# A change to a kernel

A Trainium2 kernel in raw Bass. Each change is traced through the code before it is run; then its result is given, and at the end why.

## The inputs

From the reference program:

~~~python
kernel_name = 'mk_decoder_preln_d1_seqx_r4_a5c9f9'
~~~

The reference program's inputs, by name, type and shape:

~~~text
x: float32 [16, 256, 256]
ctx_1024: float32 [16, 256, 256]
L0_attn_w_qkv: float32 [256, 768]
L0_attn_w_out: float32 [256, 256]
L0_attn_b_out: float32 [256]
L0_xattn_ln_media_w: float32 [256]
L0_xattn_ln_media_b: float32 [256]
L0_xattn_ln_lat_w: float32 [256]
L0_xattn_ln_lat_b: float32 [256]
L0_xattn_Wq: float32 [256, 512]
L0_xattn_Wk: float32 [256, 512]
L0_xattn_Wv: float32 [256, 512]
L0_xattn_Wout: float32 [512, 256]
L0_ffn_Wm: float32 [256, 256]
L0_ffn_bm: float32 [256]
L0_ffn_expert_emb: float32 [32, 16]
L0_ffn_W1: float32 [16, 32, 128]
L0_ffn_b1: float32 [16, 128]
L0_ffn_W2: float32 [16, 128, 32]
L0_ffn_b2: float32 [16, 32]
L0_ffn_Wo: float32 [256, 256]
L0_ffn_bo: float32 [256]
~~~

## The kernel

This version passes the check below. Parts that the changes do not touch are left out, as marked.

~~~python
from contextlib import ExitStack
import numpy as np
import concourse.bass as bass
from concourse import mybir
F32 = mybir.dt.float32
F16 = mybir.dt.float16
ALU = mybir.AluOpType
ACT = mybir.ActivationFunctionType
AX = mybir.AxisListType.X
P = 128
B, S, D = 16, 256, 256
TILES = B * S // P
# ... lines 13 to 18 left out
HF, HD, E, I = 8, 32, 16, 128
CH = 512
# ... lines 21 to 24 left out
        self.sem, self.credit = sem, credit
    def at(self, n):
        return n + self.credit
class Env:
# ... lines 29 to 35 left out
    def sb(self, name, shape, dt=F32):
        return self.ctx.enter_context(self.nc.sbuf_tensor(f"{self.name}_{name}", shape, dt))
    def psum(self, name, banks=1):
        shape = [P, 512] if banks == 1 else [P, banks, 512]
        return self.ctx.enter_context(self.nc.psum_tensor(f"{self.name}_ps_{name}", shape, F32))
    def sem(self, name, credit=0):
        return Count(self.ctx.enter_context(self.nc.semaphore(f"{self.name}_{name}")), credit)
    def block(self):
        return self.ctx.enter_context(self.nc.Block())
def ln_statistics(nc, dve, env, x, n, mean_var, done, at=0):
# ... lines 46 to 51 left out
def refine_rsqrt(nc, dve, rstd, var, tmp, step, at):
    nc.vector.reciprocal(rstd, rstd).then_inc(step.sem, 1)
    dve.wait_ge(step.sem, at + 1)
    nc.vector.tensor_tensor(tmp, rstd, rstd, ALU.mult).then_inc(step.sem, 1)
    dve.wait_ge(step.sem, at + 2)
    nc.vector.tensor_tensor(tmp, tmp, var, ALU.mult).then_inc(step.sem, 1)
    dve.wait_ge(step.sem, at + 3)
    nc.vector.tensor_scalar(tmp, tmp, -0.5, 1.5, ALU.mult, ALU.add).then_inc(step.sem, 1)
    dve.wait_ge(step.sem, at + 4)
    nc.vector.tensor_tensor(rstd, rstd, tmp, ALU.mult).then_inc(step.sem, 1)
    dve.wait_ge(step.sem, at + 5)
    return at + 5
W_SCALE = 256.0
A_SCALE = 16.0
PROJECTED = 1.0 / (A_SCALE * W_SCALE)
Q_SCALE = K_SCALE = 16.0
S_SCALE = DH1 ** -0.5 / (Q_SCALE * K_SCALE)
def self_attention(nc, X, C, ident, x_raw, c_raw, qk_parts, x_in, context, ident_in, w_qkv, w_out, b_out, rope):
    PAIRS = H1 // 2
    HP = PAIRS // 2
    with Env(nc, "p1") as env:
        wf = env.sb("wf", [P, 2, 5 * D])
        wh = env.sb("wh", [P, 2, 5 * D], F16)
        wl = env.sb("wl", [P, 2, 5 * D], F16)
# ... lines 76 to 83 left out
        xh = env.sb("xh", [P, 2, S], F16)
        xl = env.sb("xl", [P, 2, S], F16)
        rt = env.sb("rt", [P, 2, 2 * S])
        qkf = env.sb("qkf", [P, 2, S])
        parts = env.sb("parts", [P, 2, 2, S], F16)
        qs = env.sb("qs", [96, PAIRS, S], F16)
        ks = env.sb("ks", [96, PAIRS, 2, S], F16)
# ... lines 91 to 98 left out
        on = env.sb("on", [P, QT, D])
# ... lines 100 to 106 left out
        x_first, x_loaded, w_loaded = env.sem("x_first"), env.sem("x_loaded"), env.sem("w_loaded")
# ... lines 108 to 148 left out
        def _(sp):
            sp.sem_inc(stored.sem, stored.credit)
            xv = x_in.rearrange("b (t p) d -> p (b t) d", p=P)
            sp.dma_start(X[:, 0:FIRST, :], xv[:, 0:FIRST, :]).then_inc(x_first.sem, 16)
            sp.dma_start(wf[:, :, 0:3 * D], w_qkv.rearrange("(k p) n -> p k n", p=P)).then_inc(wf_loaded.sem, 16)
            sp.dma_start(ident[:], ident_in).then_inc(w_loaded.sem, 16)
            sp.dma_start(cs[:], rope).then_inc(w_loaded.sem, 16)
            for n in range(FIRST, TILES, FIRST):
                sp.dma_start(X[:, n:n + FIRST, :], xv[:, n:n + FIRST, :]).then_inc(x_loaded.sem, 16)
            sp.dma_start(wout[:], w_out.rearrange("(k p) n -> p k n", p=P)).then_inc(w_loaded.sem, 16)
            for t in range(QT):
                sp.dma_start(bout[:, t, :], b_out.rearrange("(a n) -> a n", a=1).broadcast_to([P, D])
                             ).then_inc(w_loaded.sem, 16)
# ... lines 162 to 165 left out
            def stack(b, n):
                half = n // 2
                pairs = slice(HP * half, HP * half + HP)
# ... lines 169 to 184 left out
        def _(dve):
# ... lines 186 to 190 left out
            def statistics(tiles, at, step_at):
                first, n = tiles.start, len(tiles)
                ln_statistics(nc, dve, env, lambda t: X[:, first + t, :], n, mv[:, first:first + n], stats, at)
                dve.wait_ge(stats.sem, at + 2 * n)
                own = slice(first, first + n)
# ... lines 196 to 199 left out
            for half in range(2):
                for k in range(2):
                    src = wf[:, k, 0:2 * D].rearrange("p (h j) -> p h j", j=DH1)
                    dst = wf[:, k, 3 * D:].rearrange("p (h j) -> p h j", j=DH1)
                    nc.vector.tensor_copy(dst[:, :, 8 * half:8 * half + 8],
# ... lines 205 to 207 left out
            def split_weights():
                dve.wait_ge(wh_ready.sem, 1)
                nc.vector.scalar_tensor_tensor(wl[:].rearrange("p k n -> p (k n)"), wf[:].rearrange("p k n -> p (k n)"),
                                               W_SCALE, wh[:].rearrange("p k n -> p (k n)"), ALU.mult, ALU.subtract
                                               ).then_inc(wl_ready.sem, 1)
            def later_stats(b):
                for t in range(QT):
                    nc.vector.bn_stats(x_raw[:, bass.ds(QT * b + t, 1), :].rearrange("p a s -> p (a s)"),
                                       X[:, bass.ds(QT * b + t, 1), :].rearrange("p a d -> p (a d)"))
# ... lines 217 to 220 left out
            def normalise(b):
                if not isinstance(b, int) or b > 0:
                    dve.wait_ge(xnT_ps.sem, xnT_ps.at(b))
                for t in range(QT):
                    nc.vector.tensor_scalar(xn[:, t, :], X[:, bass.ds(QT * b + t, 1), :].rearrange("p a d -> p (a d)"),
                                            mv[:, bass.ds(QT * b + t, 1), 0:1].rearrange("p a d -> p (a d)"),
                                            rstd[:, bass.ds(QT * b + t, 1)],
                                            ALU.subtract, ALU.mult).then_inc(xn_ready.sem, 1)
            def rope_mul(b, n):
                dve.wait_ge(qk_ps.sem, qk_ps.at(4 * b + n + 1))
                dve.wait_ge(qk_sum.sem, qk_sum.at(4 * b + n - 1))
                nc.vector.tensor_tensor(rt[:, n % 2, :], ps_p[n % 2][:], cs[:], ALU.mult).then_inc(qk_mul.sem, 1)
            def low_x(b):
                dve.wait_ge(xh_ready.sem, xh_ready.at(b + 1))
                nc.vector.scalar_tensor_tensor(xl[:].rearrange("p k s -> p (k s)"), ps_m[:], A_SCALE,
                                               xh[:].rearrange("p k s -> p (k s)"), ALU.mult, ALU.subtract
                                               ).then_inc(xT_ready.sem, 1)
            def maxima(b, u):
                for qt in range(QT):
# ... lines 240 to 243 left out
                    nc.vector.tensor_scalar(nmax[:, u % 2, qt, :], smax[:, u % 2, qt, :], -S_SCALE, None, ALU.mult
# ... lines 245 to 251 left out
            def over_sums(b, a):
# ... lines 253 to 257 left out
                for g in range(2):
                    rows = slice(QT * 4 * g, QT * 4 * (g + 1))
                    cols = slice((2 * a + g) * 4 * DH1, (2 * a + g + 1) * 4 * DH1)
                    ins = nc.vector.tensor_tensor(
                        on[:, :, cols].rearrange("p t (h j) -> p t h j", j=DH1),
                        blocks[:, rows, 0:DH1].rearrange("p (t h) j -> p t h j", t=QT),
                        rinv[:, rows].rearrange("p (t h) -> p t h", t=QT).unsqueeze(3).broadcast_to([P, QT, 4, DH1]),
                        ALU.mult)
                ins.then_inc(on_ready.sem, 1)
            def finish(b):
# ... lines 268 to 271 left out
                nc.vector.tensor_tensor(X[:, bass.ds(QT * b, QT), :], X[:, bass.ds(QT * b, QT), :], res[:],
                                        ALU.add).then_inc(x_done.sem, 1)
            def body(b, before, more, ahead):
                for u in range(PAIRS):
# ... lines 276 to 290 left out
                    if u == 3 and ahead:
                        normalise(b + 2)
# ... lines 293 to 297 left out
            normalise(0)
            split_weights()
            low_x(0)
            dve.wait_ge(w_loaded.sem, W_ALL)
            for n in range(4):
                rope_mul(0, n)
            normalise(1)
# ... lines 305 to 334 left out
        def _(act):
# ... lines 336 to 341 left out
            nc.scalar.activation(wh[:], wf[:], ACT.Copy, scale=W_SCALE).then_inc(wh_ready.sem, 1)
            roots(slice(0, FIRST), 2 * FIRST + 1)
            act.wait_ge(filled.sem, 2)
            def high_x(b):
                act.wait_ge(xnT_ps.sem, xnT_ps.at(b + 1))
                act.wait_ge(v_ps.sem, v_ps.at(b))
                nc.scalar.activation(xh[:], ps_m[:].rearrange("p (k s) -> p k s", k=2), ACT.Copy, scale=A_SCALE
                                     ).then_inc(xh_ready.sem, 1)
            def high_part(b, n):
                act.wait_ge(qk_sum.sem, qk_sum.at(4 * b + n + 1))
                act.wait_ge(stored.sem, stored.at(16 * (4 * b + n - 1)))
                nc.scalar.activation(parts[:, n % 2, 0, :], qkf[:, n % 2, :], ACT.Copy).then_inc(hi_ready.sem, 1)
            def evacuate_v(b):
                act.wait_ge(v_ps.sem, v_ps.at(b + 1))
                act.wait_ge(o_ps.sem, o_ps.at(4 * b))
                for t in range(QT):
                    ins = nc.scalar.activation(v[:, t, :, 0:DH1],
                                               ps_p[1][:, t * D:(t + 1) * D].rearrange("p (h j) -> p h j", h=H1), ACT.Copy,
                                               scale=PROJECTED)
                ins.then_inc(v_ready.sem, 1)
            def exponentials(b, u):
                for qt in range(QT):
                    act.wait_ge(nmax_ready.sem, nmax_ready.at(16 * b + 2 * u + qt + 1))
                    act.wait_ge(pT_ps.sem, pT_ps.at(16 * b + 2 * u - 2))
                    for hh in range(2):
                        nc.scalar.activation(prob[:, u % 2, qt, hh, :], ps_s[qt][:, hh * S:(hh + 1) * S], ACT.Exp,
                                             scale=S_SCALE, bias=nmax[:, u % 2, qt, hh:hh + 1]
                                             ).then_inc(exp_done.sem, 1)
            def evacuate_pT(b, u):
# ... lines 371 to 373 left out
                nc.scalar.activation(pT[:, h % 8, :, :], ps_t[0][:].rearrange("p (k q) -> p k q", k=2),
                                     ACT.Copy).then_inc(pT_act.sem, 1)
            def evacuate_o(b, g):
                act.wait_ge(o_ps.sem, o_ps.at(4 * b + g + 1))
                act.wait_ge(o_tok.sem, o_tok.at(2 * (b - 1) + g // 2 + 1))
                nc.scalar.activation(oT[:, g, :], ps_o[:, 0:S], ACT.Copy).then_inc(oT_ready.sem, 1)
            def evacuate_onT(b):
                act.wait_ge(onT_ps.sem, onT_ps.at(b + 1))
                act.wait_ge(out_ps.sem, out_ps.at(b))
                nc.scalar.activation(onT[:], ps_m[:].rearrange("p (k s) -> p k s", k=2), ACT.Copy
# ... lines 384 to 410 left out
            roots(slice(FIRST, TILES), 2 * TILES + 2)
# ... lines 412 to 419 left out
        def _(pe):
            for c in (v_ps, s_ps, pT_ps, o_ps, o_tok, onT_ps, out_ps):
                pe.sem_inc(c.sem, c.credit)
            pe.wait_ge(w_loaded.sem, W_ALL)
            def transpose_xn(b):
                pe.wait_ge(xn_ready.sem, xn_ready.at(2 * b + 2))
                pe.wait_ge(on_ready.sem, on_ready.at(2 * b - 3))
                for t in range(QT):
                    for k in range(2):
                        ins = pe.transpose(ps_m[:, k * S + t * P:k * S + (t + 1) * P], xn[:, t, k * P:(k + 1) * P],
                                           ident[:])
# ... lines 431 to 462 left out
            def transpose_p(b, u, qt):
                pe.wait_ge(exp_done.sem, exp_done.at(32 * b + 4 * u + 2 * qt + 2))
                for hh in range(2):
# ... lines 466 to 468 left out
                    for kt in range(2):
                        ins = pe.transpose(ps_t[hh][:, kt * S + qt * P:kt * S + (qt + 1) * P],
                                           prob[:, u % 2, qt, hh, kt * P:(kt + 1) * P], ident[:])
# ... lines 472 to 485 left out
            def outputs_to_tokens(b, a):
# ... lines 487 to 491 left out
                for g in range(2):
                    for t in range(QT):
                        r = QT * g + t
                        ins = pe.transpose(ps_m[:, r * P:(r + 1) * P], oT[:, 2 * a + g, t * P:(t + 1) * P], ident[:])
                ins.then_inc(o_tok.sem, 1)
            def transpose_on(b):
                pe.wait_ge(on_ready.sem, on_ready.at(2 * b + 2))
                for t in range(QT):
                    for k in range(2):
                        ins = pe.transpose(ps_m[:, k * S + t * P:k * S + (t + 1) * P], on[:, t, k * P:(k + 1) * P],
                                           ident[:])
# ... lines 503 to 551 left out
def cross_attention(nc, X, C, ident, x_raw, c_raw, media_w, media_b, lat_w, lat_b, Wq, Wk, Wv, Wout):
# ... lines 553 to 555 left out
    with Env(nc, "p2") as env:
        wf = env.sb("wf", [P, 3, 2, INNER])
        wh = env.sb("wh", [P, 3, 2, INNER], F16)
        wl = env.sb("wl", [P, 3, 2, INNER], F16)
# ... lines 560 to 571 left out
        kvh = env.sb("kvh", [P, 2, KV], F16)
        kvl = env.sb("kvl", [P, 2, KV], F16)
        qp = env.sb("qp", [P, PAIRS, 2, S], F16)
        kp = env.sb("kp", [P, PAIRS, 2, KV], F16)
        qs = env.sb("qs", [P, H2, S], F16)
        ks = env.sb("ks", [P, H2, 2, KV], F16)
# ... lines 578 to 607 left out
        w_high, w_low = env.sem("w_high"), env.sem("w_low")
# ... lines 609 to 625 left out
        def _(sp):
# ... lines 627 to 634 left out
            def stack(b, g):
                sp.wait_ge(k_low.sem, k_low.at(4 * b + 2 * g + 2))
                for hh in range(2):
                    own = slice(DH2 * hh, DH2 * hh + DH2)
                    for r in range(2):
                        rows = slice(DH2 * r, DH2 * r + DH2)
                        to_q = qs[rows, 4 * g:4 * g + 4, :].rearrange("p (j h) s -> p h j s", h=2)[:, hh]
                        to_k = ks[rows, 4 * g:4 * g + 4, :, :].rearrange("p (j h) a s -> p h j (a s)", h=2)[:, hh]
# ... lines 643 to 649 left out
        def _(dve):
# ... lines 651 to 653 left out
            for a, raw in enumerate((c_raw, x_raw)):
# ... lines 655 to 661 left out
            nc.vector.tensor_tensor(var2[:], rstd[:, TILES:], rstd[:, TILES:], ALU.mult).then_inc(step.sem, 1)
            dve.wait_ge(step.sem, 6)
            nc.vector.tensor_tensor(var2[:], var2[:], mv[:, 1, :, 1], ALU.mult).then_inc(step.sem, 1)
# ... lines 665 to 668 left out
            nc.vector.tensor_tensor(rstd[:, TILES:], rstd[:, TILES:], rstd2[:], ALU.mult).then_inc(step.sem, 1)
            dve.wait_ge(step.sem, 14)
            def normalise(b):
                if not isinstance(b, int) or b > 0:
                    dve.wait_ge(xnT_ps.sem, xnT_ps.at(2 * b))
                for a, src in enumerate((C, X)):
                    for t in range(QT):
                        nc.vector.tensor_scalar(
                            xn[:, a, t, :], src[:, bass.ds(QT * b + t, 1), :].rearrange("p a d -> p (a d)"),
                            mv[:, a, bass.ds(QT * b + t, 1), 0:1].rearrange("p a d -> p (a d)"),
                            rstd[:, bass.ds(TILES * a + QT * b + t, 1)],
                            ALU.subtract, ALU.mult).then_inc(xn_ready.sem, 1)
            def low_parts(b, j):
                for ps, high, low, buf, psum, width, scale in (
# ... lines 683 to 685 left out
                    nc.vector.scalar_tensor_tensor(buf[:, j, 1, :], psum[:, 0:width], PROJECTED * scale, buf[:, j, 0, :],
                                                   ALU.mult, ALU.subtract).then_inc(low.sem, 1)
            def maxima(b, h):
                for qt in range(QT):
# ... lines 690 to 693 left out
                    nc.vector.tensor_scalar(nmax[:, h % 2, qt:qt + 1], smax[:, h % 2, qt:qt + 1], -S_SCALE2, None, ALU.mult
                                            ).then_inc(nmax_ready.sem, 1)
            def divide(b, h):
                for qt in range(QT):
# ... lines 698 to 700 left out
                    nc.vector.tensor_scalar(prob[:, h % 2, qt, :], prob[:, h % 2, qt, :], rinv[:, h % 2, qt:qt + 1],
                                            None, ALU.mult).then_inc(prob_ready.sem, 1)
# ... lines 703 to 707 left out
            def later_stats(b):
                for t in range(QT):
                    nc.vector.bn_stats(x_raw[:, bass.ds(QT * b + t, 1), :].rearrange("p a s -> p (a s)"),
                                       X[:, bass.ds(QT * b + t, 1), :].rearrange("p a d -> p (a d)"))
            def finish(b):
                dve.wait_ge(out_ps.sem, out_ps.at(b + 1))
                nc.vector.tensor_tensor(X[:, bass.ds(QT * b, QT), :], X[:, bass.ds(QT * b, QT), :],
                                        ps_m[:].rearrange("p (t d) -> p t d", t=QT), ALU.add).then_inc(x_done.sem, 1)
            def body(b, before, more, ahead):
                for u in range(H2):
                    maxima(b, u)
                    if u >= 1:
                        evacuate_pT(b, u - 1)
                    elif before:
                        evacuate_pT(b - 1, H2 - 1)
                    divide(b, u)
                    if ahead and u == 3:
                        normalise(b + 2)
                    if before and u == 4:
                        finish(b - 1)
                    if more and u in QK_STEPS:
                        low_parts(b + 1, QK_STEPS.index(u))
# ... lines 730 to 740 stand in the diff
            body(0, False, True, True)
            with dve.Fori(1, B - 2) as b:
                body(b, True, True, True)
            body(B - 2, True, True, False)
            body(B - 1, True, False, False)
            evacuate_pT(B - 1, H2 - 1)
            finish(B - 1)
            dve.wait_ge(x_done.sem, x_done.at(B))
            later_stats(B - 1)
        @block.gpsimd
        def _(pool):
            def low_part(b, a):
                cols = slice(a * S, (a + 1) * S)
# ... lines 754 to 760 left out
        def _(act):
# ... lines 762 to 764 left out
            for n in range(3):
                nc.scalar.activation(wh[:, n], wf[:, n], ACT.Copy, scale=W_SCALE).then_inc(w_high.sem, 1)
            nc.scalar.activation(affine_s[:], affine[:], ACT.Copy, scale=A_SCALE).then_inc(w_high.sem, 1)
# ... lines 768 to 773 left out
            def evacuate_kvT(b, a):
                act.wait_ge(xnT_ps.sem, xnT_ps.at(2 * b + a + 1))
                act.wait_ge(v_ps.sem, v_ps.at(4 * b))
                for k in range(2):
                    nc.scalar.activation(kvT[:, k, a * S:(a + 1) * S], ps_m[:, k * S:(k + 1) * S], ACT.Identity,
                                         scale=affine_s[:, a, 0, k:k + 1], bias=affine_s[:, a, 1, k:k + 1]
                                         ).then_inc(kvT_ready.sem, 1)
                act.wait_ge(kvT_ready.sem, kvT_ready.at(4 * b + 2 * a + 2))
                nc.scalar.activation(kvh[:, :, a * S:(a + 1) * S], kvT[:, :, a * S:(a + 1) * S], ACT.Copy
                                     ).then_inc(kvh_ready.sem, 1)
            def high_parts(b, j):
                for ps, high, buf, psum, width, scale in ((q_ps, q_high, qp, ps_p[0], S, Q_SCALE),
# ... lines 786 to 788 left out
                    nc.scalar.activation(buf[:, j, 0, :], psum[:, 0:width], ACT.Copy, scale=PROJECTED * scale
                                         ).then_inc(high.sem, 1)
            def evacuate_v(b, t):
                act.wait_ge(v_ps.sem, v_ps.at(4 * b + t + 1))
                act.wait_ge(o_ps.sem, o_ps.at(4 * b))
                nc.scalar.activation(v[:, t, :], ps_p[t % 2][:], ACT.Copy, scale=PROJECTED).then_inc(v_ready.sem, 1)
            def exponentials(b, h):
                for qt in range(QT):
                    act.wait_ge(nmax_ready.sem, nmax_ready.at(16 * b + 2 * h + qt + 1))
                    act.wait_ge(pT_ps.sem, pT_ps.at(16 * b + 2 * h - 2))
                    nc.scalar.activation(prob[:, h % 2, qt, :], ps_s[qt][:], ACT.Exp, scale=S_SCALE2, bias=nmax[:, h % 2, qt:qt + 1],
                                         accum_out=rsum[:, h % 2, qt:qt + 1]).then_inc(exp_done.sem, 1)
            def evacuate_pT(b, h):
                act.wait_ge(pT_ps.sem, pT_ps.at(16 * b + 2 * h + 1))
                act.wait_ge(o_ps.sem, o_ps.at(4 * b + h // 2 - 1))
                nc.scalar.activation(pT[:, h % 4, 0:2, :], ps_t[0][:].rearrange("p (k q) -> p k q", k=2),
                                     ACT.Copy).then_inc(pT_act.sem, 1)
            def evacuate_o(b, j):
                act.wait_ge(o_ps.sem, o_ps.at(4 * b + j + 1))
                act.wait_ge(out_ps.sem, out_ps.at(b))
                nc.scalar.activation(oT[:, j, :], ps_o[:, 0:S], ACT.Copy).then_inc(oT_ready.sem, 1)
# ... lines 810 to 843 left out
        def _(pe):
# ... lines 845 to 847 left out
            def transpose_xn(b, a):
# ... lines 849 to 851 left out
                for t in range(QT):
                    for k in range(2):
                        ins = pe.transpose(ps_m[:, k * S + t * P:k * S + (t + 1) * P], xn[:, a, t, k * P:(k + 1) * P],
                                           ident[:])
                ins.then_inc(xnT_ps.sem, 1)
            def project_qk(b, j):
                pairs = slice(j * P, (j + 1) * P)
# ... lines 859 to 893 left out
            def transpose_p(b, h, qt):
                pe.wait_ge(prob_ready.sem, prob_ready.at(16 * b + 2 * h + qt + 1))
                for kk in range(2):
# ... lines 897 to 899 left out
                    for k in range(2):
                        kt = 2 * kk + k
                        ins = pe.transpose(ps_t[kk][:, k * S + qt * P:k * S + (qt + 1) * P],
                                           prob[:, h % 2, qt, kt * P:(kt + 1) * P], ident[:])
# ... lines 904 to 925 left out
            def body(b, before, more):
                for u in range(H2):
# ... lines 928 to 930 left out
                            transpose_xn(b + 1, 1)
                        if u >= 1:
                            transpose_p(b, u - 1, qt)
                        elif before:
                            transpose_p(b - 1, H2 - 1, qt)
                    if u < 2:
                        project_v(b, (2 * u, 2 * u + 1))
                    if before and u == 0:
                        values(b - 1, 3)
                    if more and u == 1:
                        transpose_xn(b + 1, 0)
                    if before and u == 4:
                        project_out(b - 1)
                    if u in (3, 5, 7):
# ... lines 945 to 953 stand in the diff
            with pe.Fori(1, B - 1) as b:
                body(b, True, True)
            body(B - 1, True, False)
            for qt in range(QT):
                transpose_p(B - 1, H2 - 1, qt)
# ... lines 959 to 965 stand in the diff
    HIDDEN = HF * E
    G = CT_ * HF
    with Env(nc, "p3") as env:
        wm = env.sb("wm", [P, 2, D])
        bias = env.sb("bias", [P, 2])
        bias_s = env.sb("bias_s", [P, 2])
        emb = env.sb("emb", [P, 4 * E])
        rk = env.sb("rk", [P, E])
        mv = env.sb("mv", [P, TILES, 2])
        var = env.sb("var", [P, TILES])
        rstd = env.sb("rstd", [P, TILES])
        ntmp = env.sb("ntmp", [P, TILES])
        xn = env.sb("xn", [P, CT_, D])
        xnT = env.sb("xnT", [P, 2, CH])
        hf = env.sb("hf", [P, 2, CH])
        hs = env.sb("hs", [P, 2, CH])
        hi = env.sb("hi", [P, 2, CH], F16)
        lo = env.sb("lo", [P, 2, CH], F16)
        w = env.sb("w", [P, G, E])
        w_rest = env.sb("w_rest", [P, G, E])
        top = env.sb("top", [P, G])
        eq = env.sb("eq", [P, G, E])
        hot = env.sb("hot", [P, 2, G, E])
        den = env.sb("den", [P, G])
        gates = env.sb("gates", [P, CT_, HF * E])
# ... lines 991 to 997 stand in the diff
        bob = env.sb("bob", [P, 2, D])
        fold = env.sb("fold", [P, HD])
        hx = env.sb("hx", [K1 + 3, HF, CH], F16)
        gb = env.sb("gb", [P, 2, G4, CH])
        act_out = env.sb("act_out", [P, 8, CH])
        pr = env.sb("pr", [P, 2, G4, CH])
        half = env.sb("half", [P, 2, CH])
# ... lines 1005 to 1011 stand in the diff
        ps_e = [env.psum(f"e{i}") for i in range(2)]
        ps_y = env.psum("y")
        loaded, zeroed = env.sem("loaded"), env.sem("zeroed")
        stats, std_ready, step = env.sem("stats"), env.sem("std_ready"), env.sem("step")
        xn_ready = env.sem("xn_ready")
        xnT_ps = env.sem("xnT_ps")
        xnT_ready = env.sem("xnT_ready")
        h_ps = env.sem("h_ps", 2)
        hf_ready = env.sem("hf_ready")
        hs_ready = env.sem("hs_ready")
        hi_ready = env.sem("hi_ready")
        lo_ready = env.sem("lo_ready", 2)
        logits_ps = env.sem("logits_ps", 1)
        less_max = env.sem("less_max", 1)
        exp_done = env.sem("exp_done")
        top_step = env.sem("top_step")
        gT_ps = env.sem("gT_ps", 1)
        gT_ready = env.sem("gT_ready", 1)
# ... lines 1030 to 1036 stand in the diff
        gelu_done = env.sem("gelu_done", 4)
        e_ps = env.sem("e_ps", 2)
        pr_ready = env.sem("pr_ready", 8)
        half_ready = env.sem("half_ready")
        sum_ready = env.sem("sum_ready", 8)
        c_ps = env.sem("c_ps", 2)
        comb_ready = env.sem("comb_ready", 1)
        y_ps = env.sem("y_ps", 2)
        y_part = env.sem("y_part", 1)
        y_ready = env.sem("y_ready")
        y_stored = [env.sem(f"y_stored{i}", 16) for i in range(2)]
        block = env.block()
        LOADS = 16 * (2 + 2 + 4)
        W_LOADS = 16 * (3 + 1 + 1 + 4 + 1 + 2 + 1)
        TOP = 17
        OUT_STEPS = (15, 16, 17, 18, 20, 21, 22, 23)
        @block.sync
        def _(sp):
            sp.wait_ge(zeroed.sem, 1)
            sp.dma_start(wm[:], Wm.rearrange("(k p) n -> p k n", p=P)).then_inc(loaded.sem, 16)
            sp.dma_start(rk[:], rank).then_inc(loaded.sem, 16)
            for m in range(2):
                sp.dma_start(bias[:, m:m + 1], bm[m * P:(m + 1) * P].rearrange("(p a) -> p a", a=1)
                             ).then_inc(loaded.sem, 16)
            for j in range(4):
# ... lines 1062 to 1068 stand in the diff
                             allow_slow_non_contiguous=True).then_inc(w_loaded.sem, 16)
            sp.dma_start(wo[:], Wo.rearrange("(k p) n -> p k n", p=P)).then_inc(w_loaded.sem, 16)
            for t in range(2):
                sp.dma_start(bob[:, t, :], bo.rearrange("(a n) -> a n", a=1).broadcast_to([P, D])
                             ).then_inc(w_loaded.sem, 16)
            sp.dma_start(fold[:], fold_in).then_inc(w_loaded.sem, 16)
            def store_h(c):
                for n, (buf, ready, stored) in enumerate(((hi, hi_ready, hi_stored), (lo, lo_ready, lo_stored))):
                    sp.wait_ge(ready.sem, ready.at(2 * c + 2))
                    sp.dma_start(h_parts[n].rearrange("(m p) t -> p m t", p=P)[:, :, bass.ds(CH * c, CH)], buf[:]
                                 ).then_inc(stored.sem, 16)
            def load_h(c, h):
                for r, part in enumerate((0, 1, 0)):
                    if h == 0 and r < 2:
                        stored = (hi_stored, lo_stored)[r]
                        sp.wait_ge(stored.sem, stored.at(16 * (c + 1)))
                    sp.dma_start(hx[HD * r:HD * (r + 1), h, :],
                                 h_parts[part][HD * h:HD * (h + 1), bass.ds(CH * c, CH)]).then_inc(hx_loaded[h].sem, 16)
            def load_gates(c, h):
                sp.wait_ge(pr_ready.sem, pr_ready.at(GROUPS * c + G4 * (h - 1)))
                for j in range(4):
                    src = gates_t.rearrange("(h g j) t -> h j g t", h=HF, j=4)[h, j, :, bass.ds(CH * c, CH)]
                    sp.dma_start(gb[HD * j:HD * (j + 1), h % 2, :, :], src.unsqueeze(0).broadcast_to([HD, G4, CH])
                                 ).then_inc(gb_loaded[h % 2].sem, 16)
            ov = out.rearrange("b (t p) d -> p (b t) d", p=P)
            def store_y(c, n):
                sp.wait_ge(y_ready.sem, y_ready.at(2 * c + n + 1))
# ... lines 1096 to 1105 stand in the diff
            def body(c, before, more):
                for h in range(HF):
                    load_gates(c, h)
                    if before and h < 2:
                        load_h(c, HF - 2 + h)
                    if more and h >= 4:
                        if h == 4:
                            store_h(c + 1)
                            load_h(c + 1, 0)
                            load_h(c + 1, 1)
                        if h == HF - 1:
                            sp.wait_ge(gT_stored.sem, gT_stored.at(16 * (c + 2)))
                        load_h(c + 1, h - 2)
                    if before and h in (5, 6):
# ... lines 1120 to 1130 left out
        def _(pool):
# ... lines 1132 to 1136 left out
                    pool.wait_ge(lo_stored.sem, lo_stored.at(16 * c))
                    nc.gpsimd.tensor_tensor(lo[:, m, :], hs[:, m, :], hi[:, m, :], ALU.subtract
                                            ).then_inc(lo_ready.sem, 1)
            def add_groups(c, h):
                pool.wait_ge(pr_ready.sem, pr_ready.at(GROUPS * c + G4 * (h + 1)))
                pool.wait_ge(sum_ready.sem, sum_ready.at(8 * c + h))
                nc.gpsimd.tensor_tensor(half[:], pr[:, h % 2, 0:2, :], pr[:, h % 2, 2:4, :], ALU.add
                                        ).then_inc(half_ready.sem, 1)
                pool.wait_ge(half_ready.sem, half_ready.at(8 * c + h + 1))
                pool.wait_ge(c_ps.sem, c_ps.at(2 * c + h // 4 - 1))
                nc.gpsimd.tensor_tensor(sums[:, h, :], half[:, 0, :], half[:, 1, :], ALU.add
                                        ).then_inc(sum_ready.sem, 1)
            def body(c, more):
                for h in range(HF):
# ... lines 1151 to 1156 stand in the diff
            body(CHUNKS - 1, False)
        @block.vector
        def _(dve):
            for c in (less_max, pr_ready, comb_ready, y_part):
                dve.sem_inc(c.sem, c.credit)
            nc.vector.memset(emb[:], 0.0).then_inc(zeroed.sem, 1)
            for t in range(TILES):
                nc.vector.bn_aggr(mv[:, t, :], x_raw[:, t, :]).then_inc(stats.sem, 1)
            dve.wait_ge(stats.sem, TILES)
            nc.vector.tensor_scalar(var[:], mv[:, :, 1], EPS, None, ALU.add).then_inc(stats.sem, 1)
            dve.wait_ge(std_ready.sem, 1)
            refine_rsqrt(nc, dve, rstd[:], var[:], ntmp[:], step, 0)
            def normalise(c, tiles):
                if not isinstance(c, int) or c > 0:
                    dve.wait_ge(xnT_ps.sem, xnT_ps.at(2 * c))
                for t in tiles:
                    nc.vector.tensor_scalar(xn[:, t, :], X[:, bass.ds(CT_ * c + t, 1), :].rearrange("p a d -> p (a d)"),
                                            mv[:, bass.ds(CT_ * c + t, 1), 0:1].rearrange("p a d -> p (a d)"),
                                            rstd[:, bass.ds(CT_ * c + t, 1)],
                                            ALU.subtract, ALU.mult).then_inc(xn_ready.sem, 1)
            def wide(a):
                return a.unsqueeze(2).broadcast_to([P, G, E])
            def selected(c, n):
                dve.wait_ge(top_step.sem, top_step.at(TOP * c + n))
            def less_maximum(c):
                logits = ps_f[:].rearrange("p (g e) -> p g e", e=E)
# ... lines 1183 to 1186 left out
            def softmax(c):
# ... lines 1188 to 1192 left out
                nc.vector.tensor_tensor(w[:], w[:], wide(den[:]), ALU.mult).then_inc(top_step.sem, 1)
                selected(c, 4)
            def mark_largest(c, n):
# ... lines 1196 to 1201 left out
                nc.vector.tensor_tensor(eq[:], eq[:], rk[:].unsqueeze(1).broadcast_to([P, G, E]), ALU.mult
                                        ).then_inc(top_step.sem, 1)
                selected(c, at + 3)
            def choose(c, n):
# ... lines 1206 to 1210 left out
                if n == 0:
                    nc.vector.scalar_tensor_tensor(w_rest[:].rearrange("p g e -> p (g e)"),
                                                   hot[:, 0].rearrange("p g e -> p (g e)"), -2.0,
                                                   w[:].rearrange("p g e -> p (g e)"), ALU.mult, ALU.add
                                                   ).then_inc(top_step.sem, 1)
                    selected(c, at + 3)
            def make_gates(c):
# ... lines 1218 to 1220 left out
                nc.vector.tensor_tensor(gates[:].rearrange("p t (h e) -> p (t h) e", e=E), eq[:], w[:], ALU.mult
                                        ).then_inc(top_step.sem, 1)
                selected(c, TOP)
            def gate(c, n):
# ... lines 1225 to 1229 left out
                nc.vector.scalar_tensor_tensor(pr[:, h % 2, g, :], ps_e[n % 2][:], b2c[:, g:g + 1], gb[:, h % 2, g, :],
                                               ALU.add, ALU.mult).then_inc(pr_ready.sem, 1)
# ... lines 1232 to 1235 left out
            def finish(c, n):
# ... lines 1237 to 1241 left out
                nc.vector.tensor_tensor(y[:, n, :, :], y[:, n, :, :], X[:, bass.ds(CT_ * c + 2 * n, 2), :], ALU.add
                                        ).then_inc(y_ready.sem, 1)
            def body(c, before, more):
                for n in range(GROUPS):
                    gate(c, n)
                    if more:
                        if n == 0:
                            normalise(c + 1, range(CT_))
# ... lines 1250 to 1252 left out
                            softmax(c + 1)
                        if n in (17, 21):
                            mark_largest(c + 1, (n - 17) // 4)
                        if n in (19, 23):
                            choose(c + 1, (n - 19) // 4)
                        if n == 25:
                            make_gates(c + 1)
                    if before and n == 12:
                        evacuate_comb(c - 1, 1)
                    if before and n in (18, 23):
                        finish(c - 1, (n - 18) // 5)
                    if n == 26:
                        evacuate_comb(c, 0)
# ... lines 1266 to 1288 stand in the diff
            for n in range(2):
                mark_largest(0, n)
                choose(0, n)
            make_gates(0)
            body(0, False, True)
            with dve.Fori(1, CHUNKS - 1) as c:
                body(c, True, True)
            body(CHUNKS - 1, True, False)
            evacuate_comb(CHUNKS - 1, 1)
            for n in range(2):
                finish(CHUNKS - 1, n)
        @block.scalar
        def _(act):
            for c in (gT_ready, gT_stored, gelu_done):
                act.sem_inc(c.sem, c.credit)
            act.wait_ge(stats.sem, TILES + 1)
            nc.scalar.activation(rstd[:], var[:], ACT.Sqrt).then_inc(std_ready.sem, 1)
# ... lines 1306 to 1311 stand in the diff
                nc.scalar.activation(xnT[:, k, :], ps_f[:], ACT.Copy).then_inc(xnT_ready.sem, 1)
            def evacuate_h(c, m):
                act.wait_ge(h_ps.sem, h_ps.at(2 * c + m + 1))
                act.wait_ge(logits_ps.sem, logits_ps.at(c))
                nc.scalar.activation(hf[:, m, :], ps_f[:], ACT.Identity, bias=bias[:, m:m + 1]).then_inc(hf_ready.sem, 1)
                act.wait_ge(lo_ready.sem, lo_ready.at(2 * c))
                nc.scalar.activation(hs[:, m, :], ps_f[:], ACT.Identity, bias=bias_s[:, m:m + 1], scale=H_SCALE
                                     ).then_inc(hs_ready.sem, 1)
            def high_part(c, m):
                act.wait_ge(hs_ready.sem, hs_ready.at(2 * c + m + 1))
                act.wait_ge(hi_stored.sem, hi_stored.at(16 * c))
                nc.scalar.activation(hi[:, m, :], hs[:, m, :], ACT.Copy).then_inc(hi_ready.sem, 1)
            def exponentials(c):
                act.wait_ge(less_max.sem, less_max.at(c + 1))
                nc.scalar.activation(w[:], w[:], ACT.Exp).then_inc(exp_done.sem, 1)
            def evacuate_gates(c):
                act.wait_ge(gT_ps.sem, gT_ps.at(c + 1))
                act.wait_ge(gT_stored.sem, gT_stored.at(16 * c))
                nc.scalar.activation(gT[:], ps_f[:], ACT.Copy).then_inc(gT_ready.sem, 1)
            def store_gates(c):
                act.wait_ge(gT_ready.sem, gT_ready.at(c + 1))
                act.dma_start(gates_t[:, bass.ds(CH * c, CH)], gT[:]).then_inc(gT_stored.sem, 16)
            def gelu(c, i):
                act.wait_ge(u_ps.sem, u_ps.at(HIDDEN * c + i + 1))
                act.wait_ge(e_ps.sem, e_ps.at(GROUPS * c + i // 4 - 1))
                nc.scalar.activation(act_out[:, i % 8, :], ps_u[i % 4][:], ACT.Gelu,
                                     scale=1.0 / (H_SCALE * W_SCALE)).then_inc(gelu_done.sem, 1)
# ... lines 1339 to 1369 left out
        def _(pe):
            for c in (h_ps, logits_ps, gT_ps, e_ps, c_ps, y_ps):
                pe.sem_inc(c.sem, c.credit)
            def transpose_xn(c, k):
# ... lines 1374 to 1378 left out
                for t in range(CT_):
                    ins = pe.transpose(ps_f[:, t * P:(t + 1) * P], xn[:, t, k * P:(k + 1) * P], ident[:])
                ins.then_inc(xnT_ps.sem, 1)
            def project_h(c, m, part):
                tok, k = divmod(part, 2)
                cols = slice(tok * CH // 2, (tok + 1) * CH // 2)
# ... lines 1385 to 1401 left out
            def transpose_gates(c):
                pe.wait_ge(top_step.sem, top_step.at(TOP * c + TOP))
                pe.wait_ge(less_max.sem, less_max.at(c + 1))
                for t in range(CT_):
                    ins = pe.transpose(ps_f[:, t * P:(t + 1) * P], gates[:, t, :], ident[:])
                ins.then_inc(gT_ps.sem, 1)
            def up(c, i):
                h, e = divmod(i, E)
# ... lines 1410 to 1412 left out
                pe.matmul(ps_u[i % 4][:], w1[:, e, :], hx[:, h, :], start=True, stop=True).then_inc(u_ps.sem, 1)
            def down(c, n):
# ... lines 1415 to 1417 left out
                for j in range(4):
                    ins = pe.matmul(ps_e[n % 2][HD * j:HD * (j + 1), :], w2[:, 4 * g + j, :],
                                    act_out[:, (4 * n + j) % 8, :], start=True, stop=True, skip_group_check=True)
                ins.then_inc(e_ps.sem, 1)
            def combine(c, q):
# ... lines 1423 to 1425 left out
                for j in range(4):
                    ins = pe.matmul(ps_y[HD * j:HD * (j + 1), :], fold[:], sums[:, 4 * q + j, :],
# ... lines 1428 to 1452 left out
                            logits(c + 1, (2 * n - 26, 2 * n - 25))
                        if n == 27:
                            transpose_gates(c + 1)
                    if before and n == 12:
                        combine(c - 1, 1)
                    if before and n in OUT_STEPS:
                        project_out(c - 1, *divmod(OUT_STEPS.index(n) // 2, 2), OUT_STEPS.index(n) % 2)
                    if n == 26:
                        combine(c, 0)
            pe.wait_ge(loaded.sem, LOADS)
            for k in range(2):
                transpose_xn(0, k)
            for m in range(2):
                for part in range(4):
# ... lines 1467 to 1475 stand in the diff
            body(CHUNKS - 1, True, False)
            down(CHUNKS - 1, GROUPS - 1)
            combine(CHUNKS - 1, 1)
            for n in range(2):
                for t in range(2):
                    for k in range(2):
                        project_out(CHUNKS - 1, n, t, k)
def constants():
    p = np.arange(P)
    theta = np.float32(1.0) / np.float32(10000.0) ** (np.arange(0, DH1, 2, dtype=np.float32) / np.float32(DH1))
    angle = np.outer(np.arange(S, dtype=np.float32), theta.astype(np.float32)).astype(np.float32)
    angle = np.concatenate([angle, angle], axis=1)[:, p % DH1].T
    sign = np.where(p % DH1 < DH1 // 2, -1.0, 1.0).astype(np.float32)[:, None]
    table = np.concatenate([np.cos(angle), sign * np.sin(angle)], axis=1).astype(np.float32)
    return {
        "ident_in": np.eye(P, dtype=np.float32),
        "rope": (table * np.float32(Q_SCALE * PROJECTED)).astype(np.float32),
        "rank": np.broadcast_to(np.arange(E, 0, -1, dtype=np.float32), (P, E)).copy(),
        "fold_in": np.tile(np.eye(HD, dtype=np.float32), (P // HD, 1)),
    }
# ... lines 1496 to 1501 stand in the diff
        X, ident, x_raw = (ctx.enter_context(nc.sbuf_tensor(name, shape, F32)) for name, shape in
                           (("X", [P, TILES, D]), ("ident", [P, P]), ("x_raw", [P, TILES, 6])))
# ... lines 1504 to 1510 stand in the diff
        "L0_ffn_Wm", "L0_ffn_bm", "L0_ffn_expert_emb", "L0_ffn_W1", "L0_ffn_b1", "L0_ffn_W2", "L0_ffn_b2",
        "L0_ffn_Wo", "L0_ffn_bo"]
def kernel(**inputs):
    import concourse.bacc as bacc
    from concourse.bass_utils import run_bass_kernel_spmd
    nc = bacc.Bacc("TRN2", target_bir_lowering=False, num_devices=1)
    arrays, args = {}, []
    for name, a in [(n, inputs[n]) for n in _INS] + list(constants().items()):
        a = np.ascontiguousarray(a)
        arrays[f"in_{name}_dram"] = a
        args.append(nc.dram_tensor(f"in_{name}_dram", a.shape, mybir.dt.from_np(a.dtype), kind="ExternalInput").ap())
    args.append(nc.dram_tensor("out_0_dram", (B, S, D), F32, kind="ExternalOutput").ap())
    decoder(nc, *args)
    r = run_bass_kernel_spmd(nc, [arrays], core_ids=[0])
    return r.results[0]["out_0_dram"]
~~~

## The check

Each version is built for the chip and then run in the instruction-level simulator with its race detector on. The run must end, and the outputs must be finite and agree with the reference within bounds. A version can fail by a data race, a semaphore race, a deadlock, NaN or inf, wrong values, a read of memory that it has not written, or a refusal by the build. The simulator fills memory that was never written with NaN and refuses most reads of bytes that still belong to an earlier tile.

## Change 1, to the kernel above

~~~diff
--- before.py
+++ after.py
@@ -730,11 +730,11 @@
                     if before and u == 6:
                         dve.wait_ge(x_done.sem, x_done.at(b))
                         later_stats(b - 1)
+            normalise(0)
             dve.wait_ge(w_high.sem, 3)
             nc.vector.scalar_tensor_tensor(wl[:].rearrange("p w k n -> p (w k n)"), wf[:].rearrange("p w k n -> p (w k n)"),
                                            W_SCALE, wh[:].rearrange("p w k n -> p (w k n)"), ALU.mult, ALU.subtract
                                            ).then_inc(w_low.sem, 1)
-            normalise(0)
             for j in range(PAIRS):
                 low_parts(0, j)
             normalise(1)
@@ -945,9 +945,9 @@
                         values(b, u // 2 - 1)
                     if more and u in QK_STEPS:
                         project_qk(b + 1, QK_STEPS.index(u))
-            pe.wait_ge(w_low.sem, 1)
             transpose_xn(0, 0)
             transpose_xn(0, 1)
+            pe.wait_ge(w_low.sem, 1)
             for j in range(PAIRS):
                 project_qk(0, j)
             body(0, False, True)
@@ -959,7 +959,7 @@
             values(B - 1, 3)
             project_out(B - 1)
 H_SCALE = 16.0
-def ffn(nc, X, ident, x_raw, h_parts, gates_t, Wm, bm, expert_emb, rank, W1, b1, W2, b2, Wo, bo, fold_in, out):
+def ffn(nc, X, ident, x_raw, b1_parts, h_parts, gates_t, Wm, bm, expert_emb, rank, W1, b1, W2, b2, Wo, bo, fold_in, out):
     G4 = E // 4
     K1 = 3 * HD
     GROUPS = HF * G4
@@ -991,7 +991,8 @@
         gT = env.sb("gT", [P, CH])
         w1h = env.sb("w1h", [K1, E, I], F16)
         w1 = env.sb("w1", [K1 + 3, E, I], F16)
-        b1p = env.sb("b1p", [1, 3, E * I], F16)
+        b1f = env.sb("b1f", [E, 2, I])
+        b1p = env.sb("b1p", [E, 3, I], F16)
         w2 = env.sb("w2", [P, E, HD])
         b2c = env.sb("b2c", [P, G4])
         wo = env.sb("wo", [P, 2, D])
@@ -1005,7 +1006,6 @@
         sums = env.sb("sums", [P, 8, CH])
         comb = env.sb("comb", [P, 2, CH])
         y = env.sb("y", [P, 2, 2, D])
-        b1f = pr[0:1].rearrange("p a g t -> p a (g t)")
         w1f = sums[0:K1, 0:E * I // CH].rearrange("p a (e i) -> p (a e) i", i=I)
         ps_f = env.psum("f")
         ps_u = [env.psum(f"u{i}") for i in range(4)]
@@ -1030,7 +1030,8 @@
         hi_stored, lo_stored = env.sem("hi_stored", 16), env.sem("lo_stored", 16)
         gT_stored = env.sem("gT_stored", 16)
         w_loaded, prep = env.sem("w_loaded"), env.sem("prep")
-        b1_placed, w1_ready = env.sem("b1_placed"), env.sem("w1_ready")
+        b1_stored, b1_placed = env.sem("b1_stored"), env.sem("b1_placed")
+        w1_high, w1_low, ones_ready = env.sem("w1_high"), env.sem("w1_low"), env.sem("ones_ready")
         hx_loaded = [env.sem(f"hx_loaded{h}") for h in range(HF)]
         gb_loaded = [env.sem(f"gb_loaded{i}") for i in range(2)]
         u_ps = env.sem("u_ps")
@@ -1062,7 +1063,7 @@
                 sp.dma_start(emb[HD * j:HD * (j + 1), E * j:E * (j + 1)], expert_emb).then_inc(loaded.sem, 16)
             for r in range(3):
                 sp.dma_start(w1f[HD * r:HD * (r + 1), :, :], W1.rearrange("e d i -> d e i")).then_inc(w_loaded.sem, 16)
-            sp.dma_start(b1f[:, 0, :], b1.rearrange("(a e) i -> a (e i)", a=1)).then_inc(w_loaded.sem, 16)
+            sp.dma_start(b1f[:, 0, :], b1).then_inc(w_loaded.sem, 16)
             sp.dma_start(w2[:], W2.rearrange("e i o -> i e o")).then_inc(w_loaded.sem, 16)
             for j in range(4):
                 sp.dma_start(b2c[HD * j:HD * (j + 1), :], b2.rearrange("(g j) o -> j o g", j=4)[j],
@@ -1096,10 +1097,10 @@
                 sp.dma_start(ov[:, bass.ds(CT_ * c + 2 * n, 2), :], y[:, n, :, :]).then_inc(y_stored[n].sem, 16)
             for c in (*y_stored, hi_stored, lo_stored):
                 sp.sem_inc(c.sem, c.credit)
-            for r in range(3):
-                sp.wait_ge(prep.sem, 3 + 2 * r)
-                sp.dma_start(w1[K1 + r:K1 + r + 1, :, :], b1p[:, r, :].rearrange("a (e i) -> a e i", e=E)
-                             ).then_inc(b1_placed.sem, 16)
+            sp.wait_ge(prep.sem, 6)
+            sp.dma_start(b1_parts.rearrange("r e i -> e r i"), b1p[:]).then_inc(b1_stored.sem, 16)
+            sp.wait_ge(b1_stored.sem, 16)
+            sp.dma_start(w1[K1:K1 + 3, :, :], b1_parts).then_inc(b1_placed.sem, 16)
             store_h(0)
             for h in range(HF):
                 load_h(0, h)
@@ -1151,6 +1152,8 @@
                     add_groups(c, h)
                     if more and h == 1:
                         low_parts(c + 1)
+            nc.gpsimd.memset(hx[K1:K1 + 3, :, :], H_SCALE).then_inc(ones_ready.sem, 1)
+            pool.wait_ge(ones_ready.sem, 1)
             low_parts(0)
             with pool.Fori(0, CHUNKS - 1) as c:
                 body(c, True)
@@ -1266,23 +1269,20 @@
             normalise(0, range(CT_))
             dve.wait_ge(w_loaded.sem, W_LOADS)
             nc.vector.tensor_scalar(b1f[:, 0, :], b1f[:, 0, :], W_SCALE, None, ALU.mult).then_inc(prep.sem, 1)
-            nc.vector.memset(hx[K1:K1 + 3, :, :], H_SCALE).then_inc(prep.sem, 1)
-            dve.wait_ge(prep.sem, 2)
+            dve.wait_ge(prep.sem, 1)
             for r in range(3):
                 nc.vector.tensor_copy(b1p[:, r, :], b1f[:, r % 2, :]).then_inc(prep.sem, 1)
-                dve.wait_ge(prep.sem, 3 + 2 * r)
+                dve.wait_ge(prep.sem, 2 + 2 * r)
                 if r < 2:
                     nc.vector.tensor_tensor(b1f[:, (r + 1) % 2, :], b1f[:, r % 2, :], b1p[:, r, :], ALU.subtract
                                             ).then_inc(prep.sem, 1)
-                    dve.wait_ge(prep.sem, 4 + 2 * r)
-            nc.vector.tensor_scalar(w1h[:], w1f[:], W_SCALE, None, ALU.mult).then_inc(w1_ready.sem, 1)
-            dve.wait_ge(w1_ready.sem, 1)
-            nc.vector.tensor_copy(w1[0:2 * HD], w1h[0:2 * HD]).then_inc(w1_ready.sem, 1)
+                    dve.wait_ge(prep.sem, 3 + 2 * r)
+            dve.wait_ge(w1_high.sem, 2)
             nc.vector.scalar_tensor_tensor(w1[2 * HD:K1].rearrange("p e i -> p (e i)"),
                                            w1f[2 * HD:K1].rearrange("p e i -> p (e i)"), W_SCALE,
                                            w1h[2 * HD:K1].rearrange("p e i -> p (e i)"), ALU.mult, ALU.subtract
-                                           ).then_inc(w1_ready.sem, 1)
-            dve.wait_ge(w1_ready.sem, 3)
+                                           ).then_inc(w1_low.sem, 1)
+            dve.wait_ge(w1_low.sem, 1)
             dve.wait_ge(loaded.sem, LOADS)
             less_maximum(0)
             softmax(0)
@@ -1306,6 +1306,9 @@
             act.wait_ge(loaded.sem, LOADS)
             nc.scalar.activation(bias_s[:], bias[:], ACT.Copy, scale=H_SCALE).then_inc(std_ready.sem, 1)
             act.wait_ge(std_ready.sem, 2)
+            act.wait_ge(w_loaded.sem, W_LOADS)
+            for rows, dst in ((slice(0, 2 * HD), w1), (slice(2 * HD, K1), w1h)):
+                nc.scalar.activation(dst[rows], w1f[rows], ACT.Copy, scale=W_SCALE).then_inc(w1_high.sem, 1)
             def evacuate_xnT(c, k):
                 act.wait_ge(xnT_ps.sem, xnT_ps.at(2 * c + k + 1))
                 act.wait_ge(h_ps.sem, h_ps.at(2 * c))
@@ -1467,9 +1470,10 @@
                     project_h(0, m, part)
             logits(0, range(CT_))
             pe.wait_ge(w_loaded.sem, W_LOADS)
-            pe.wait_ge(prep.sem, 2)
-            pe.wait_ge(b1_placed.sem, 48)
-            pe.wait_ge(w1_ready.sem, 3)
+            pe.wait_ge(ones_ready.sem, 1)
+            pe.wait_ge(b1_placed.sem, 16)
+            pe.wait_ge(w1_high.sem, 2)
+            pe.wait_ge(w1_low.sem, 1)
             body(0, False, True)
             with pe.Fori(1, CHUNKS - 1) as c:
                 body(c, True, True)
@@ -1496,6 +1500,7 @@
 def decoder(nc, x, ctx_1024, w_qkv, w_out, b_out, media_w, media_b, lat_w, lat_b, Wq, Wk, Wv, Wout,
             Wm, bm, expert_emb, W1, b1, W2, b2, Wo, bo, ident_in, rope, rank, fold_in, out):
     qk_parts = nc.dram_tensor("qk_parts", [4, P, 2, S], F16).ap()
+    b1_parts = nc.dram_tensor("b1_parts", [3, E, I], F16).ap()
     h_parts = nc.dram_tensor("h_parts", [2, D, B * S], F16).ap()
     gates_t = nc.dram_tensor("gates_t", [HF * E, B * S], F32).ap()
     with ExitStack() as ctx:
@@ -1504,7 +1509,7 @@
         with nc.sbuf_tensor("C", [P, TILES, D], F32) as C, nc.sbuf_tensor("c_raw", [P, TILES, 6], F32) as c_raw:
             self_attention(nc, X, C, ident, x_raw, c_raw, qk_parts, x, ctx_1024, ident_in, w_qkv, w_out, b_out, rope)
             cross_attention(nc, X, C, ident, x_raw, c_raw, media_w, media_b, lat_w, lat_b, Wq, Wk, Wv, Wout)
-        ffn(nc, X, ident, x_raw, h_parts, gates_t, Wm, bm, expert_emb, rank, W1, b1, W2, b2, Wo, bo, fold_in, out)
+        ffn(nc, X, ident, x_raw, b1_parts, h_parts, gates_t, Wm, bm, expert_emb, rank, W1, b1, W2, b2, Wo, bo, fold_in, out)
 _INS = ["x", "ctx_1024", "L0_attn_w_qkv", "L0_attn_w_out", "L0_attn_b_out",
         "L0_xattn_ln_media_w", "L0_xattn_ln_media_b", "L0_xattn_ln_lat_w", "L0_xattn_ln_lat_b",
         "L0_xattn_Wq", "L0_xattn_Wk", "L0_xattn_Wv", "L0_xattn_Wout",
~~~

### Trace

**Step 1: the hunks.**
- Cross attention, vector: `normalise(0)` moves above `dve.wait_ge(w_high.sem, 3)` and the `wl` instruction. Buffers `xn`, `wl`; semaphores `xn_ready`, `w_low`.
- Cross attention, tensor: `pe.wait_ge(w_low.sem, 1)` moves below the two `transpose_xn` calls, which write `ps_m`.
- `ffn` takes `b1_parts`; `b1f` becomes its own tile [16,2,128] F32; `b1p` becomes [16,3,128] F16; the view of `pr[0:1]` goes.
- Semaphores: `w1_ready` goes; `b1_stored`, `w1_high`, `w1_low`, `ones_ready` come.
- Sync: `b1f` is loaded as 16 rows; three copies into `w1` become a store to DRAM and a load into `w1[96:99]`.
- Pool: memset of `hx[96:99]` with its own wait.
- Vector: renumbered `prep`, one remaining `w1` instruction.
- Scalar: two activations fill `w1[0:64]` and `w1h[64:96]`.
- Tensor: new waits before `body(0, ...)`.
- `decoder`: DRAM tensor `b1_parts` [3,16,128] F16, passed on.

**Step 2: the moved `normalise(0)`.** Do its inputs exist that early? It reads `mv`, `rstd`, `C` and `X`. The last `rstd` write is followed by `dve.wait_ge(step.sem, 14)`, still ahead of it. With b = 0 there is no `xnT_ps` wait, and this is the first write of `xn`. It gives `xn_ready` 2 × QT = 4 increments. The removed predecessor concerned only `wf`/`wh`. Then `w_high` >= 3 still guards the read of all three slices of `wh`. Allocation lines around `xn` are left out, so an alias cannot be examined; no printed line shows one.

**Step 3: the moved wait on the tensor queue.** Did `w_low` cover anything the transposes need? They read `xn` and `ident` and write `ps_m`. Their wait lines are left out, but formerly `w_low` was incremented before `normalise(0)`, so it could never have covered `xn`; the hidden wait had to. `ident` comes from the first phase. `project_qk(0, j)` is the first user of the split weights, and it follows `pe.wait_ge(w_low.sem, 1)`. `w_low` rises after the vector queue has seen `w_high` >= 3, so `wh` is covered by the chain too.

**Step 4: what now starts earlier.** `xnT_ps` can now rise before `wl` is written. The scalar engine then runs `evacuate_kvT(0, a)`, reading `affine_s`, the fourth `w_high` increment. The vector queue's own `w_high` wait asks for only three; what protects `affine_s` is in 768 to 773 and is unchanged. Could a cycle arise? The `wh` activations stand in the scalar queue before `evacuate_kvT` is defined and called, so the vector wait on 3 does not depend on a transpose. `normalise(1)` waits `xnT_ps.at(2)`, two transposes that need nothing from `wl`. No cycle.

**Step 5: the `b1` chain.** `b1` is two-dimensional with shape [16,128], since the old rearrange was `(a e) i`; it matches `b1f[:, 0, :]`. The count is still 13 transfers: 3+1+1+4+1+2+1, so `W_LOADS` = 208 agrees. Values of `prep`: scale gives 1, wait 1; r=0 copy gives 2, wait 2, subtract gives 3, wait 3; r=1 copy 4, wait 4, subtract into slot 0 gives 5, wait 5; r=2 reads slot 0, copy 6, wait 6. Every `b1p` and `b1f` read follows a wait on its writer. Sync waits `prep` 6, which is the final value.

**Step 6: DRAM round trip.** Store: `b1_parts` viewed [16,3,128] from `b1p` [16,3,128]. Load: `w1[96:99]` [3,16,128] from `b1_parts` [3,16,128]. Row 96 + r, expert e, column i receives `b1p[e, r, i]`, the same value as before. Is the read ordered after the write? Two DMAs on one queue are not, by the Trainium skill's DMA page; it asks for the first one's full completion count. `sp.wait_ge(b1_stored.sem, 16)` is that count, with only one user of the semaphore. Both sides have innermost runs of 128 contiguous F16, and the partition is dimension 0 in SBUF. The tensor queue waits `b1_placed` 16 for the one load.

**Step 7: `w1` halves on the scalar engine.** `W_LOADS` is awaited first. Operands start at partitions 0 and 64, SBUF to SBUF, F32 to F16. `w1h[0:64]` is now unwritten; does anyone read it? The only printed read is `w1h[2 * HD:K1]`, rows 64 to 95, which the second activation writes. `w1_high` reaches 2 before the vector instruction runs. Both its inputs start at partition 64, so they share a quadrant. Its output rows 64:96 meet neither 0:64 nor 96:99. High rows 0:64 and the subtrahend are rounded by the same engine, so high plus low still sums to the scaled weight.

**Step 8: reuse of the `w1f` bytes.** `w1f` is `sums[0:96, 0:4]`. The first overwrite is `add_groups(0, 0)`, which needs `pr_ready.at(4)` = 12, four gates beyond the credit of 8. The gates sit behind `dve.wait_ge(w1_high.sem, 2)` and `w1_low` 1 in the vector queue. Scalar and vector reads of `w1f` are therefore complete. The `pr` alias with `b1f` no longer exists.

**Step 9: pool memset.** `hx[96:99]` is F16 in SBUF, value 16, on an engine with SBUF access. `load_h` writes rows 0 to 95 only. The reader `up` comes after `pe.wait_ge(ones_ready.sem, 1)`; nothing else increments it. The vector engine no longer needs it. Could it hit bytes still in use by the previous phase? The vector memset of `emb` also begins without any wait, but that alone proves nothing. The memset belongs to a block opened after the `p2` environment has closed, and its final consumers (`x_done`, `later_stats`) belong to the earlier block. The implementation of the block end is not printed; this remains a small doubt.

**Step 10: cycles in `ffn`.** Sync's loads wait only for `zeroed`. Scalar then needs `stats`, `loaded`, `w_loaded`, all independent of its later work. Vector emits `prep` 6 before waiting on `w1_high`, so sync proceeds to `store_h(0)`. The tensor queue transposes, projects and forms logits before the new waits. Pool waits on its own memset only. All four tensor waits have reachable values: 1, 16, 2, 1.

**Step 11: space and other users.** `b1p` falls from 12288 to 768 bytes per partition while `b1f` adds 1024, so SBUF use shrinks. Semaphores grow by three; about fifty are visible in this phase, under the 256 on the core, of which some are reserved. The `ffn` signature and call place `b1_parts` in the same position.

**Step 12: weighing.** No hunk yields a fault on the printed lines. The riskiest new access is the load of `w1[96:99]` from bytes just stored in DRAM, closed by `sp.wait_ge(b1_stored.sem, 16)`; next is the scalar read of `w1f`, closed by the vector wait on `w1_high` 2. Remaining doubt lies in hidden aliases and the phase boundary. The forecast is a pass.

Verdict before the run: it passes the check (chance of passing: 88 in 100).

### Result

The version passed the check.

## Why change 1 passed

A near version failed with a data race:

~~~text
RaceCondition: Serialization hazard (Pool instruction with Q7 core 0 writing SBUF partitions 96-111 then Pool instruction with Q7 core 6 writing SBUF partitions 96-111): the earlier instruction is Pool instruction #181 and engine Pool is only synchronized with Pool instructions through #180 when the current instruction issues; two Q7 cores both reading, or both writing, the same 16 SBUF partitions at the same time can corrupt data and hang the Pool engine (seen on trn2 hardware). Make the Pool engine wait for the earlier instruction's completion before it issues the current one.
Earlier instruction:
[cut]
~~~

From that version to this one:

~~~diff
--- before.py
+++ after.py
@@ -1154,4 +1154,5 @@
                         low_parts(c + 1)
             nc.gpsimd.memset(hx[K1:K1 + 3, :, :], H_SCALE).then_inc(ones_ready.sem, 1)
+            pool.wait_ge(ones_ready.sem, 1)
             low_parts(0)
             with pool.Fori(0, CHUNKS - 1) as c:
~~~

The easiest place to break was the move of the `hx[K1:K1 + 3, :, :]` memset from vector to Pool. K1 is 96, so core 0, counted from the operand's start, writes the group 96-111. Next on Pool comes `low_parts(0)`, whose printed `nc.gpsimd.tensor_tensor(lo[:, m, :], ...)` starts at partition 0, so core 6 writes 96-111. The buffers differ, but the partition group is the same.

`pool.wait_ge(ones_ready.sem, 1)` keeps this right: it waits for the memset's own completion increment. Removing that line is the whole difference in the near version, and its message names core 0 then core 6, both writing 96-111. The pair is likely the memset and the first `lo` subtract. The printed `pool.wait_ge(lo_stored.sem, lo_stored.at(16 * c))` asks 16 at c = 0, met by sync's credit, so it says nothing of the memset.

The rule of two cores on one group comes from the message. The Trainium skill's GPSIMD page adds that consecutive Pool instructions are no barrier between cores. In the passing kernel the memset stood on vector, so this Pool pair did not exist. Another new order, store then load of `b1_parts`, is closed by `sp.wait_ge(b1_stored.sem, 16)`.

On a chip. No chip run of this version is shown, and a pass in the simulator leaves that open.

The trace in hindsight. The forecast was right, but no step examined the Pool pair. Step 1 noted the memset "with its own wait"; step 9 tested only `load_h`, `up` and the phase boundary. Step 10 says "Pool waits on its own memset only". False: `low_parts(0)` also waits `lo_stored` for 16, supplied by `sp.sem_inc` before `sp.wait_ge(prep.sem, 6)`, so that wait closes no cycle. Steps 5, 6 and 8 recount correctly: 208 for `W_LOADS`, `prep` ending at 6, `pr_ready` 12. Steps 2, 3 and 4 leaned on left-out lines for aliases, the transposes' waits and `affine_s`; step 9 left the block end open. The pass settles these for the checker.

To carry over. When a write moves to Pool, compute the partition group each Q7 core touches, counted from the operand's start, for it and its Pool neighbours. If different cores write one group, look for a wait on the earlier instruction's completion, even when the buffers differ.
